# Ternary weight quantisation: scale each weight into the low end of fp8 in one Vector pass, recover the sign at the PSUM evacuation, and adjust the related scalars, semaphores and waits

A Trainium2 kernel in raw Bass, reviewed for correctness before it was run.

## The reference

~~~python
import numpy as np
import jax
import jax.numpy as jnp
def _softmax(x, axis=-1):
    return jax.nn.softmax(x, axis=axis)
def _gelu(x):
    return jax.nn.gelu(x, approximate=True)
def _silu(x):
    return jax.nn.silu(x)
def _sigmoid(x):
    return jax.nn.sigmoid(x)
def _layernorm(x, axis=-1, eps=1e-05):
    m = jnp.mean(x, axis=axis, keepdims=True)
    v = jnp.var(x, axis=axis, keepdims=True)
    return (x - m) / jnp.sqrt(v + eps)
def _scatter_add(tgt, idx, src, axis=0):
    return tgt.at[idx].add(src)
def _segment_sum(src, seg, n):
    return jax.ops.segment_sum(src, seg, n)
kernel_name = 'mk_adaln_ffn_d1_seqx_r4_18b7fc'
def setup_inputs(seed: int=0):
    np.random.seed(seed)
    _w = jnp.asarray
    def _rec_inputs():
        import jax
        import jax.numpy as jnp
        _rk = jax.random.key(seed)
        x = -0.000125 + 0.9999 * jax.random.normal(jax.random.fold_in(_rk, 1), (64, 64, 1024), jnp.float32)
        _lenS = 64 - jax.random.randint(jax.random.fold_in(_rk, 7), (64,), 0, max(1, 64 // 4) + 1, jnp.int32)
        _lenS2 = 64 - jax.random.randint(jax.random.fold_in(_rk, 8), (64,), 0, max(1, 64 // 4) + 1, jnp.int32)
        cond_128 = 0.0061147 + 1.02565 * jax.random.normal(jax.random.fold_in(_rk, 11), (64, 128), jnp.float32)
        return (x, cond_128)
    x, cond_128 = _rec_inputs()
    def _L0_cond_setup():
        import jax, jax.numpy as jnp
        import numpy as np
        K = 8
        T = 1.0
        D_EMBD = 128
        IN_C = 64
        OUT_C = 64
        BS = 32
        H = 1024
        HID = 128
        key = jax.random.key(seed)
        ks = jax.random.split(key, 10)
        s = lambda fan_in: 1.0 / np.sqrt(fan_in)
        return {'x': jax.random.normal(ks[0], (BS, IN_C, H), dtype=jnp.float32), 'embedding': jax.random.normal(ks[1], (BS, D_EMBD), dtype=jnp.float32), 'W0': jax.random.normal(ks[2], (D_EMBD, HID), dtype=jnp.float32) * s(D_EMBD), 'b0': jnp.zeros((HID,), dtype=jnp.float32), 'W1': jax.random.normal(ks[3], (HID, HID), dtype=jnp.float32) * s(HID), 'b1': jnp.zeros((HID,), dtype=jnp.float32), 'W2': jax.random.normal(ks[4], (HID, K), dtype=jnp.float32) * s(HID), 'b2': jnp.zeros((K,), dtype=jnp.float32), 'weight': jax.random.normal(ks[5], (K, OUT_C, IN_C, 1), dtype=jnp.float32) * s(IN_C), 'bias_k': jax.random.normal(ks[6], (K, OUT_C), dtype=jnp.float32) * 0.1}
    _L0_cond_all = _L0_cond_setup()
    _L0_cond_in = {k: v for k, v in _L0_cond_all.items() if k in ('W0', 'b0', 'W1', 'b1', 'W2', 'b2', 'weight', 'bias_k')}
    del _L0_cond_all
    def _L0_ffn_setup():
        import jax, jax.numpy as jnp
        import numpy as np
        EPS = 1e-05
        def _bitlinear(x, w):
            scale = jnp.mean(jnp.abs(w))
            q = jnp.round(jnp.clip(w / (scale + EPS), -1.0, 1.0))
            deq = q * scale
            return x @ deq.T
        key = jax.random.key(seed)
        k1, k2, k3, k4 = jax.random.split(key, 4)
        B, S, H, I = (4, 512, 1024, 2752)
        return {'hidden_states': jax.random.normal(k1, (B, S, H), dtype=jnp.float32), 'w_gate': jax.random.normal(k2, (I, H), dtype=jnp.float32) * 0.02, 'w_up': jax.random.normal(k3, (I, H), dtype=jnp.float32) * 0.02, 'w_down': jax.random.normal(k4, (H, I), dtype=jnp.float32) * 0.02}
    _L0_ffn_all = _L0_ffn_setup()
    _L0_ffn_in = {k: v for k, v in _L0_ffn_all.items() if k in ('w_gate', 'w_up', 'w_down')}
    del _L0_ffn_all
    return {'x': x, 'cond_128': cond_128, 'L0_cond_W0': _L0_cond_in['W0'], 'L0_cond_b0': _L0_cond_in['b0'], 'L0_cond_W1': _L0_cond_in['W1'], 'L0_cond_b1': _L0_cond_in['b1'], 'L0_cond_W2': _L0_cond_in['W2'], 'L0_cond_b2': _L0_cond_in['b2'], 'L0_cond_weight': _L0_cond_in['weight'], 'L0_cond_bias_k': _L0_cond_in['bias_k'], 'L0_ffn_w_gate': _L0_ffn_in['w_gate'], 'L0_ffn_w_up': _L0_ffn_in['w_up'], 'L0_ffn_w_down': _L0_ffn_in['w_down']}
def reference(x, cond_128, L0_cond_W0, L0_cond_b0, L0_cond_W1, L0_cond_b1, L0_cond_W2, L0_cond_b2, L0_cond_weight, L0_cond_bias_k, L0_ffn_w_gate, L0_ffn_w_up, L0_ffn_w_down):
    import jax
    import jax.numpy as jnp
    def _L0_cond_ref(x, embedding, W0, b0, W1, b1, W2, b2, weight, bias_k):
        import jax, jax.numpy as jnp
        import numpy as np
        K = 8
        T = 1.0
        D_EMBD = 128
        IN_C = 64
        OUT_C = 64
        BS = 32
        H = 1024
        HID = 128
        h = jax.nn.gelu(embedding @ W0 + b0, approximate=False)
        h = jax.nn.gelu(h @ W1 + b1, approximate=False)
        att = jax.nn.softmax((h @ W2 + b2) / T, axis=-1)
        agg_w = jnp.einsum('bk,koi->boi', att, weight[..., 0])
        agg_b = att @ bias_k
        out = jnp.einsum('boi,bih->boh', agg_w, x) + agg_b[:, :, None]
        return out
    def _L0_ffn_ref(hidden_states, w_gate, w_up, w_down):
        import jax, jax.numpy as jnp
        import numpy as np
        EPS = 1e-05
        def _bitlinear(x, w):
            scale = jnp.mean(jnp.abs(w))
            q = jnp.round(jnp.clip(w / (scale + EPS), -1.0, 1.0))
            deq = q * scale
            return x @ deq.T
        gate = _bitlinear(hidden_states, w_gate)
        up = _bitlinear(hidden_states, w_up)
        inter = gate * up
        out = _bitlinear(inter, w_down)
        return out
    x = x + _L0_ffn_ref(_L0_cond_ref(x, cond_128, L0_cond_W0, L0_cond_b0, L0_cond_W1, L0_cond_b1, L0_cond_W2, L0_cond_b2, L0_cond_weight, L0_cond_bias_k), L0_ffn_w_gate, L0_ffn_w_up, L0_ffn_w_down)
    return x
_drawn_inputs = setup_inputs
def setup_inputs(seed=0):
    import zlib
    import numpy as np
    out = dict(_drawn_inputs(seed))
    spreads = {'L0_cond_b0': (0.0, 0.8), 'L0_cond_b1': (0.0, 2.0), 'L0_cond_b2': (0.0, 2.0)}
    factors = {'cond_128': 7.162,
     'L0_cond_W0': 6.831,
     'L0_cond_W1': 6.348,
     'L0_cond_W2': 6.016,
     'L0_cond_weight': 2.848,
     'L0_cond_bias_k': 8.0,
     'L0_ffn_w_gate': 2.936,
     'L0_ffn_w_up': 2.809,
     'L0_ffn_w_down': 2.813}
    for name, (base, spread) in spreads.items():
        noise = np.random.default_rng([zlib.crc32(name.encode()), seed]).standard_normal(out[name].shape)
        drawn = base * np.exp(spread * noise) if base else spread * noise
        out[name] = jnp.asarray(drawn.astype(out[name].dtype))
    for name, factor in factors.items():
        out[name] = (out[name] * factor).astype(out[name].dtype)
    return out
~~~

## The kernel before

This version passed the check below.

Parts that the change does not touch are left out, as marked.

~~~python
import concourse.bass as bass
from concourse import mybir
from contextlib import ExitStack
def adaln_ternary_ffn(nc: bass.Bass, x, cond, w0, b0, w1, b1, w2, b2, wk, bias_k, w_gate, w_up, w_down, out):
    f32, bf16, f16, f8, i32 = (mybir.dt.float32, mybir.dt.bfloat16, mybir.dt.float16,
                               mybir.dt.float8e4, mybir.dt.int32)
    ALU, ACT, AX = mybir.AluOpType, mybir.ActivationFunctionType, mybir.AxisListType
    P = 128
    B, C, H = x.shape
    F = w_gate.shape[0]
    NK = wk.shape[0]
    EPS = 1e-5
    TOK = 512
    NT = TOK // P
    NC = B * C // TOK
    BC = TOK // C
    KH = H // P
    FT = F // P
    FR = F - FT * P
    assert FR == 64 and C == 64
    GU = 2 * FT + 1
    UP = FT + 1
    HB = H // TOK
    DN = NT * HB
    OO = P // NK
    OG = C // OO
    CT = 1024
    DP = -(-F // CT)
    L1_LOG = 13
    PROD = 2.0 ** -15
    EXPONENT = 0x7F800000
    NG, ND = FT + 1, KH * DP
    NQ = 2 * NG + ND
    tiles = []
    for w, order in ((w_gate, range(NG)), (w_up, [FT, *range(FT)])):
        for f in order:
            rows = min(P, F - f * P)
            tiles.append((w[f * P:f * P + rows, :], rows, H))
    for r in range(KH):
        for m in range(DP):
            cols = min(CT, F - m * CT)
            tiles.append((w_down[r * P:(r + 1) * P, m * CT:m * CT + cols], P, cols))
    SLOTS = ([("xr", t) for t in range(4)] + [("raw", 0)], [("wd", i) for i in range(5)],
             [("wu", i) for i in range(5)], [("inter", i) for i in range(3, 10)], [("ys", i) for i in range(4)])
    base, wd, wu, it, yy = SLOTS
    loads = []
    loads += [(n, True, True, s) for n, s in enumerate(wd + base + it + wu)]
    loads += [(NG + m, True, False, s) for m, s in zip((19, 20, 21), wd)]
    held = wd[3:] + base + wd[:3] + yy + [("prod", 0)] + it[3:]
    loads += [(NG + m, True, True, s) for m, s in zip([*range(4, 19), *range(4)], held)]
    loads += [(NG + m, False, True, s) for m, s in zip((19, 20, 21), held)]
    HOLD = 9
    loads += [(2 * NG + n, True, False, (base[1:] + wd[:3])[i % 7]) for i, n in enumerate(range(HOLD, ND))]
    last = yy + [base[4], base[3], base[1], base[2], base[0]]
    loads += [(2 * NG + n, True, True, s) for n, s in enumerate(last)]
    loads += [(2 * NG + n, False, True, last[(n - HOLD) % HOLD]) for n in range(HOLD, ND)]
    def hidden(n):
        return n if n < NG else (n - 1) % NG
# ... lines 59 to 61 left out
    SUM_DVE = (0, 1, 7, 10, 17, 20)
# ... lines 63 to 66 left out
    NM = 4
    SCD = 3
    HALF = TOK // 2
    KQ = KH // 2
    NPR = FT // 2
    NS = NPR + 1
    RING = 3
    BLK = KQ * P
    PART = 7 * BLK
    FIRST = 2
    A11, A21, A12, A22, S1, S2, S3, S4 = range(8)
    GRP = NPR // 2
    NCB = 2 * NPR + 1 + NPR
    OPERAND = {"P1": A11, "P6": S2, "P5": S1, "P2": A12, "P7": S3, "P4": A22, "P3": S4}
    SLOT = {"P1": 0, "P2": 1, "P4": 2, "P5": 3, "P6": 4, "P7": 5, "P3": 6}
    QUADS = ("P1", 0), ("P1", 1), ("P5", 0), ("P6", 0), ("P6", 1), ("P5", 1), ("P7", 0), ("P7", 1)
    DOWN = (QUADS + (("P4", 0), ("P4", 1), ("P3", 0), ("P2", 0), ("P2", 1), ("P3", 1)),
            QUADS + (("D", 0), ("D", 1), ("P4", 0), ("P4", 1), ("P3", 0), ("P2", 0), ("P2", 1), ("P3", 1)))
    ND2 = len(DOWN[0]) + len(DOWN[1])
    CHAIN = {"P1": "B", "P6": "B", "P7": "B", "P4": "B", "P2": "B", "P5": "C", "P3": "C", "D": "D"}
    AFTER = {"P6": "P1", "P7": "P6", "P4": "P7", "P2": "P4", "P3": "P5"}
    OUT = {"P1": (0, 0), "P2": (0, 0), "P6": (0, 1), "P3": (0, 1), "P4": (2, 0), "P7": (2, 1), "P5": (2, 1), "D": (2, 1)}
    BLOCK = {"P1": 0, "P6": 1, "P5": 2, "P2": 3, "P7": 4, "P4": 5, "P3": 6}
# ... lines 90 to 118 left out
    with ctx:
        def sb(name, shape, dt):
            return ctx.enter_context(nc.sbuf_tensor(name, shape, dt))
        def sem(name):
            return ctx.enter_context(nc.semaphore(name))
# ... lines 124 to 129 left out
        yp = sb("yp", [P, KH, 2, TOK], f16)
        ys = sb("ys", [P, KH, TOK], f32)
        xa = sb("xa", [P, NT, H], f32)
        xr = sb("xr", [P, NT, H], f32)
        aT = sb("aT", [P, B // 2, C], f32)
        ablk = sb("ablk", [P, NT, P], f32)
        biasb = sb("biasb", [B, C], f32)
        bbc = sb("bbc", [P, TOK], f32)
        prod = sb("prod", [P, 2, TOK], f32)
        g_r = sb("g_r", [P, TOK], f32)
        hi_r = sb("hi_r", [P, TOK], f16)
        ab = sb("ab", [P, 2, TOK], bf16)
        l1 = sb("l1", [P, TOK], bf16)
        p2 = sb("p2", [P, TOK], f32)
        p2b = l1[0:1, :]
        scl = bbc
        raw5 = sb("raw5", [P, CT], f32)
        msk = sb("msk", [P, NM, CT], f8)
        junk = msk[:, :, :].rearrange("p m n -> p (m n)").bitcast(bf16)
        identb = sb("identb", [P, P], bf16)
        onesb = sb("onesb", [P, P], bf16)
        ones = sb("ones", [P, P], f32)
        attT = sb("attT", [NK, B], f32)
        biask = sb("biask", [NK, C], f32)
        wsum = sb("wsum", [P, ND], f32)
        tot = sb("tot", [P, 3], f32)
        mean = sb("mean", [P, 3], f32)
        thr = sb("thr", [P, 3], f32)
        nthr = sb("nthr", [P, 3], f32)
        kk = sb("kk", [P, 3], f32)
        p2t = sb("p2t", [P, NT], f32)
        osc = sb("osc", [P, NT], f32)
        def slot(which, i):
            if which == "xr":
                return xr[:, i, :]
            if which == "raw":
                return raw5[:, :]
            if which == "prod":
                return prod[:, :, :].rearrange("p a n -> p (a n)")
            if which == "inter":
                return inter[:, 2 * i:2 * i + 2, :].rearrange("p a n -> p (a n)")
            if which == "ys":
                return ys[:, 2 * i:2 * i + 2, :].rearrange("p a n -> p (a n)")
            w = {"wu": wuT, "wd": wdT}[which][:, :, :].rearrange("p a n -> p (a n)")
            return w[:, i * 4 * CT:(i + 1) * 4 * CT].bitcast(f32)
        def raw(e):
            n, _, _, s = loads[e]
            return slot(*s)[0:tiles[n][1], 0:tiles[n][2]]
        def part(f, i):
            return inter[:, f, :].bitcast(f16)[:, i * TOK:(i + 1) * TOK]
        def early(n):
            return inter[:, n, :]
        w0_sb, w1_sb = early(0)[:, 0:P], early(0)[:, P:2 * P]
        w2_sb = early(0)[:, 2 * P:2 * P + NK]
        b0_sb, b1_sb = early(0)[:, 272:273], early(0)[:, 273:274]
        b2_sb = early(0)[0:B, 280:280 + NK]
# ... lines 186 to 196 left out
        attd = inter[:, 4:6, :].rearrange("p h (o b) -> p h o b", b=B // 2)
        def agg_copy(copy, h, g, done):
            half = B // 4
            src = ps[g][:, :].rearrange("p (o t e) -> p o t e", o=OO, e=2)
            dst = aT[:, :, :].rearrange("p t (o g) -> p o t g", g=OG)
            for e in range(2):
                copy(dst[e * C:(e + 1) * C, :, h * half:(h + 1) * half, g],
                     src[e * C:(e + 1) * C, :, :, e]).then_inc(done, 1)
        def bias_row(c):
            return biasd[bass.ds(c * BC, BC), :].rearrange("b o -> (b o)").unsqueeze(0).broadcast_to([P, TOK])
# ... lines 207 to 209 left out
        ps = [ctx.enter_context(nc.psum_tensor(f"ps{i}", [P, TOK], f32)) for i in range(8)]
        GUB, DNB, YB = ps[0:4], ps[4:6], ps[6:8]
        PB, PC, PA, WRB = (ps[0], ps[1]), (ps[2], ps[3]), ps[4], ps[5]
        DBANK = ({"B": (ps[5], ps[4]), "C": (ps[0], ps[2])},
                 {"B": (ps[1], ps[4]), "C": (ps[3], ps[5]), "D": (ps[0], ps[2])})
        wcomb = nc.dram_tensor("wcomb", [NS, 2, P, PART // 4], f32).ap()
        dcomb = nc.dram_tensor("dcomb", [NPR, P, PART // 4], f32).ap()
        biasd = nc.dram_tensor("biasd", [B, C], f32).ap()
# ... lines 218 to 245 left out
        PAIRW = PART * 2 // 4
# ... lines 247 to 261 left out
        ps8 = [p[:, :].bitcast(f8) for p in ps]
        def quantised(n):
            rows, cols = tiles[n][1:]
            src, buf = raw(q_load[n]), msk[0:rows, n % NM, :]
            both = cols // (2 * P) * 2 * P
            parts = [(src[:, 0:both].rearrange("p (i c) -> p i c", i=2),
                      buf[:, 0:both].rearrange("p (c i) -> p i c", i=2))]
            if cols > both:
                parts.append((src[:, both:cols], buf[:, both:2 * cols - both].rearrange("p (c i) -> p i c", i=2)[:, 0, :]))
            return parts
        s_cond = sem("s_cond")
        s_cond2 = sem("s_cond2")
        s_cond3 = sem("s_cond3")
        s_ident0 = sem("s_ident0")
        s_ident = sem("s_ident")
        s_pe = sem("s_pe")
        s_cv = sem("s_cv")
        s_ca = sem("s_ca")
        s_agg = sem("s_agg")
        s_aggv = sem("s_aggv")
        s_agg1 = sem("s_agg1")
        slots = sorted({s for _, _, _, s in loads})
        s_raw = {s: sem(f"s_raw_{s[0]}{s[1]}") for s in slots}
        s_sum_act = sem("s_sum_act")
        s_sum_dve = sem("s_sum_dve")
        s_tot = sem("s_tot")
        s_totm = sem("s_totm")
        s_mean = sem("s_mean")
        s_thr = sem("s_thr")
        s_gtv = sem("s_gtv")
        s_q = sem("s_q")
        s_t = sem("s_t")
        s_te = sem("s_te")
        s_x = sem("s_x")
        s_xr = sem("s_xr")
        s_ablk = sem("s_ablk")
        s_bb = sem("s_bb")
        s_bbv = sem("s_bbv")
        s_bst = sem("s_bst")
        s_bias = sem("s_bias")
        s_y = sem("s_y")
        s_yv = sem("s_yv")
        s_abs = sem("s_abs")
        s_l1 = sem("s_l1")
        s_norm = sem("s_norm")
        s_pos = sem("s_pos")
        s_p2 = sem("s_p2")
        s_p2b = sem("s_p2b")
        s_scl = sem("s_scl")
        s_p2T = sem("s_p2T")
        s_p2v = sem("s_p2v")
        s_osc = sem("s_osc")
        s_ysc = sem("s_ysc")
        s_yscp = sem("s_yscp")
        s_yhi = sem("s_yhi")
        s_ylo = sem("s_ylo")
        s_gu = sem("s_gu")
# ... lines 319 to 361 left out
        def _(sp):
# ... lines 363 to 380 left out
            for e, (n, _, _, s) in enumerate(loads):
                if e in small:
                    for dst, src in small[e][1]:
                        sp.dma_start(dst, src).then_inc(small[e][0], 16)
                if e == 4:
                    load_x(0)
                if s in last_in:
                    n0, _, quant, _ = loads[last_in[s]]
                    if quant:
                        sp.wait_ge(s_q, n0 + 1)
                    else:
                        act, count = sum_count(summed.index(last_in[s]))
# ... lines 393 to 400 left out
            load_x(1)
            sp.wait_ge(s_q, NQ)
            load_bias(1)
            store(0)
# ... lines 405 to 410 left out
            def ring_load(p):
                at = (p % RING) * 2 * PART
                if p < NPR:
                    dst = wg_flat[:, at:at + 2 * PART].bitcast(f32).rearrange("p (h n) -> p h n", h=2)
                    sp.dma_start(dst, wcomb[p].rearrange("h p n -> p h n")).then_inc(s_ring[p % RING], 16)
                else:
                    sp.dma_start(wg_flat[:, at:at + PART].bitcast(f32), wcomb[p, 0]).then_inc(s_ring[p % RING], 16)
# ... lines 418 to 421 left out
            def down_load(g):
                dst = wd_flat[:, 0:GRP * PART].bitcast(f32).rearrange("p (q n) -> p q n", q=GRP)
                sp.dma_start(dst, dcomb[g * GRP:(g + 1) * GRP].rearrange("q p n -> p q n")).then_inc(s_wd, 16)
            def pairs(c):
                for p in range(RING, NS):
                    sp.wait_ge(s_m3, NS * (c - FIRST) + p - RING + 1)
# ... lines 428 to 462 left out
        def raw_arrived(eng, e):
            s = loads[e][3]
            eng.wait_ge(s_raw[s], 16 * sum(x[3] == s for x in loads[:e + 1]))
        @block.gpsimd
        def _(pool):
# ... lines 468 to 499 left out
        def _(pe):
# ... lines 501 to 619 left out
            def product(c, p, what):
# ... lines 621 to 661 left out
                for h in range(2 if p < NPR else 1):
                    out = bank[:, h * HALF:(h + 1) * HALF]
                    for k in range(KQ):
                        w = ring(p, h, BLOCK[what], k)
                        for i in range(2):
                            last = nc.tensor.matmul(out, w, operand(i, OPERAND[what])[:, k, :],
                                                    start=(start and h + k + i == 0), stop=(k == KQ - 1 and i == 1),
                                                    skip_group_check=True)
                last.then_inc(s_done[what], 1)
            def rest(c):
                waited(c)
                for k in range(KH):
                    for i in range(2):
                        last = mm(WRB[:, :].rearrange("p (t n) -> p t n", t=2), wrT[:, k, :], both_halves(i, k),
                                  start=(k + i == 0), stop=(k == KH - 1 and i == 1))
                last.then_inc(s_wr, 1)
            def leftover(bank, t, n, start):
                cols, rows = slice(n * TOK, (n + 1) * TOK), slice(t * P, (t + 1) * P)
# ... lines 680 to 683 left out
            def down_group(c, g, more):
                n, done = NS * (c - FIRST), DN * FIRST + ND2 * (c - FIRST) + g * len(DOWN[0])
                for d, (what, j) in enumerate(DOWN[g]):
# ... lines 687 to 710 left out
                    else:
# ... lines 712 to 721 left out
                        if g and what in ("P2", "P3", "P4"):
                            last = leftover(bank, OUT[what][0] + j, OUT[what][1], False)
                    last.then_inc(s_dn, 1)
                    if more and g and d == 4:
                        norms_T(c + 1)
# ... lines 727 to 740 left out
            for what, n in order0:
# ... lines 742 to 745 left out
                elif what == "G":
                    if n == 0:
                        pe.wait_ge(s_te, 1)
                    else:
                        pe.wait_ge(s_te, n + 1)
                    group(0, n)
                elif what == "U":
                    pe.wait_ge(s_te, NG + n + 1)
                    group(0, FT + n)
            for k in range(KH):
# ... lines 756 to 763 left out
            chunk(1, True)
            def pairs(c, more):
                for p in range(NS):
                    if p == GRP + 1:
# ... lines 768 to 790 left out
        def _(act):
# ... lines 792 to 798 left out
            def hi_y(c, k):
                if isinstance(c, int) and c == 0 and k >= SCD:
                    act.wait_ge(s_yscp, k - SCD + 1)
                else:
                    act.wait_ge(s_ysc, KH * c + k + 1 - (0 if isinstance(c, int) and c == 0 else KH - SCD))
                nc.scalar.copy(yp[:, k, 0, :], ys[:, k, :]).then_inc(s_yhi, 1)
            def residual(c, t):
                act.wait_ge(s_x, 16 * (c + 1))
                if isinstance(c, int) and c == 0:
                    act.wait_ge(s_q, 1 + max(n for n, e in q_load.items() if loads[e][3] == ("xr", t)))
                else:
                    act.wait_ge(s_st[t], 16 * HB * c)
                nc.scalar.copy(xr[:, t, :], xa[:, t, :]).then_inc(s_xr, 1)
            def raw_sum(i):
                e = summed[i]
# ... lines 814 to 822 left out
                nc.scalar.activation(dst[0:rows, 0:tiles[n][2]], raw(e), ACT.Abs,
                                     accum_out=wsum[0:rows, col:col + 1]).then_inc(s_sum_act, 1)
            act.wait_ge(s_pe, 2)
            nc.scalar.activation(h1, ps[1][:, 0:B], ACT.Gelu, bias=b0_sb).then_inc(s_ca, 1)
            act.wait_ge(s_pe, 3)
            nc.scalar.activation(h2, ps[2][:, 0:B], ACT.Gelu, bias=b1_sb).then_inc(s_ca, 1)
            act.wait_ge(s_cv, 3)
            nc.scalar.activation(ex, lg, ACT.Exp, bias=nmx, accum_out=esum).then_inc(s_ca, 1)
            raw_sum(2)
            act.wait_ge(s_bb, 1)
            nc.scalar.copy(biasb[:, :], ps[6][0:B, 0:C]).then_inc(s_bbv, 1)
            raw_sum(3)
            act.wait_ge(s_bbv, 1)
            nc.scalar.dma_start(biasd, biasb[:, :]).then_inc(s_bst, 16)
            act.wait_ge(s_bst, 16)
            nc.scalar.dma_start(bbc[:, :], bias_row(0)).then_inc(s_bias, 16)
            def copy_T(n):
                act.wait_ge(s_t, n + 1)
                bank = ps8[4 + n % 2]
                pairs = bank[:, 0:KH * P].rearrange("p (q f i) -> p i q f", f=P, i=2)
                def blocks(dst):
                    return dst.rearrange("p (i q) f -> p i q f", i=2)
                if n < 2 * NG:
                    f = hidden(n)
                    if f < FT:
                        dst = (wgT, wuT)[n // NG][:, :, f * P:(f + 1) * P]
                    else:
                        dst = wrT[:, :, (n // NG) * FR:(n // NG + 1) * FR]
                    rows = tiles[n][1]
                    nc.scalar.copy(blocks(dst), pairs[:, :, :, 0:rows], saturate=False).then_inc(s_te, 1)
                    return
                r, m = divmod(n - 2 * NG, DP)
                f0, nf = m * (CT // P), min(CT // P, FT - m * (CT // P))
                last = nc.scalar.copy(blocks(wdT[:, f0:f0 + nf // 2 * 2, r * P:(r + 1) * P]),
                                      pairs[:, :, 0:nf // 2, :], saturate=False)
                if f0 + nf == FT:
                    nc.scalar.copy(wdT[:, FT - 1, r * P:(r + 1) * P], pairs[:, 0, nf // 2, :], saturate=False)
                    for h in range(2):
                        last = nc.scalar.copy(wdT[h * FR:(h + 1) * FR, FT, r * P:(r + 1) * P],
                                              pairs[0:FR, 0, nf // 2 + 1, :], saturate=False)
                last.then_inc(s_te, 1)
            for n in (4, 5, 6, 8, 9):
                raw_sum(n)
            for k, n in enumerate((11, 12, 13, 14, 15, 16, 18, 19)):
                magnitudes(0, k)
                raw_sum(n)
            raw_sum(21)
            for g in range(OG):
                act.wait_ge(s_agg, OG + g + 1)
                agg_copy(nc.scalar.copy, 1, g, s_agg1)
            for k in range(KH):
                hi_y(0, k)
            copy_T(0)
            def gate(c, f):
                act.wait_ge(s_gu, GU * c + f + 1)
                if f == 0 and not (isinstance(c, int) and c == 0):
                    act.wait_ge(s_dn, DN * c)
                if isinstance(c, int) and c == 0:
                    for n, e in q_load.items():
                        if loads[e][3] == ("inter", f // 2):
                            act.wait_ge(s_q, n + 1)
                nc.scalar.copy(inter[:, f, :], GUB[f % 4][:, :]).then_inc(s_gv, 1)
            def up(c, u):
                if u == 0:
                    act.wait_ge(s_gu, GU * c + FT + 1)
                    if isinstance(c, int) and c == 0:
                        before = [n for what, n in order0[:order0.index(("U", 0))] if what == "S"]
                        act.wait_ge(s_sum_act, sum(on_act[:max(before) + 1]))
                    nc.scalar.copy(g_r[C:P, :], GUB[FT % 4][0:C, :]).then_inc(s_gr, 1)
                    act.wait_ge(s_uv, UP * c + 1)
                    nc.scalar.copy(hi_r[C:P, :], prod[C:P, 0, :]).then_inc(s_hir, 1)
                    nc.scalar.copy(inter_r[0:C, :], prod[C:P, 0, :]).then_inc(s_uhi, 1)
                else:
                    act.wait_ge(s_uv, UP * c + u + 1)
                    nc.scalar.copy(part(u - 1, 0), prod[:, u % 2, :]).then_inc(s_uhi, 1)
            for what, n in order0:
                if what == "T" and n:
# ... lines 900 to 922 left out
            def hi_quarters(c):
                act.wait_ge(s_ysc, KH * c + SCD)
                for s in range(8):
                    if s >= S1:
                        act.wait_ge(s_sy, 4 * (c - FIRST) + {S1: 1, S2: 3, S3: 3, S4: 4}[s])
                    nc.scalar.copy(operand(0, s), quarter(s)).then_inc(s_yhi, 1)
            chunk(1, True)
            def width(p):
                return TOK if p < NPR else HALF
            def copy_p1(c, p):
                n, w = NS * (c - FIRST) + p, width(p)
                act.wait_ge(s_m1, n + 1)
                if p or not (isinstance(c, int) and c == FIRST):
                    act.wait_ge(s_c11, n)
                nc.scalar.copy(t1[:, 0:w], PB[p % 2][:, 0:w]).then_inc(s_t1, 1)
            def copy_p16(c, p):
                n, w = NS * (c - FIRST) + p, width(p)
                act.wait_ge(s_m6, n + 1)
                if p >= 2:
                    act.wait_ge(s_c12, n - 1)
                nc.scalar.copy(q6[p % 2][:, 0:w], PB[p % 2][:, 0:w]).then_inc(s_q6, 1)
            def copy_p167(c, p):
                n, w = NS * (c - FIRST) + p, width(p)
                act.wait_ge(s_m7, n + 1)
                if p:
                    act.wait_ge(s_c22, n)
                nc.scalar.copy(q67[:, 0:w], PB[p % 2][:, 0:w]).then_inc(s_q67, 1)
            def gate21(c, p):
                act.wait_ge(s_m4, NS * (c - FIRST) + p + 1)
                if p:
                    act.wait_ge(s_i21, NS * (c - FIRST) + p)
                elif not (isinstance(c, int) and c == FIRST):
                    act.wait_ge(s_last, c - FIRST)
                nc.scalar.copy(g21, PB[p % 2][:, 0:HALF]).then_inc(s_g21, 1)
            def hi_blocks(c, p):
                act.wait_ge(s_i12, NPR * (c - FIRST) + p + 1)
                nc.scalar.copy(pair_parts(p, 0, 0, 3), blocks4[p % 2][:, HALF:4 * HALF]).then_inc(s_hiA, 1)
            def hi_sums(c, p):
                act.wait_ge(s_sums, 4 * (NPR * (c - FIRST) + p) + 4)
                nc.scalar.copy(pair_parts(p, 0, 3, 4), sums).then_inc(s_hiS, 1)
            def hi_rest(c):
                act.wait_ge(s_wr, c - FIRST + 1)
                nc.scalar.copy(g_r[C:P, :], WRB[0:C, :]).then_inc(s_gr, 1)
                act.wait_ge(s_uvr, c - FIRST + 1)
                nc.scalar.copy(hi_r[C:P, :], blocks4[0][C:P, TOK:2 * TOK]).then_inc(s_hir, 1)
                nc.scalar.copy(inter_r[0:C, :], blocks4[0][C:P, TOK:2 * TOK]).then_inc(s_uhi, 1)
            def pairs(c, more):
                for p in range(NS):
                    copy_p1(c, p)
# ... lines 972 to 985 left out
                act.wait_ge(s_last, c - FIRST + 1)
                nc.scalar.copy(f_last[0], blocks4[0][:, 0:TOK]).then_inc(s_uhi, 1)
                if more:
                    hi_quarters(c + 1)
# ... lines 990 to 994 left out
        def _(dve):
            V = nc.vector
# ... lines 997 to 1005 left out
            dve.wait_ge(s_pe, 4)
            V.tensor_tensor(lg, ps[3][0:B, 0:NK], b2_sb, ALU.add).then_inc(s_cv, 1)
            dve.wait_ge(s_cv, 2)
            V.tensor_reduce(nmx, lg, AX.X, ALU.max, negate=True).then_inc(s_cv, 1)
            dve.wait_ge(s_ca, 3)
            V.reciprocal(rsum, esum).then_inc(s_cv, 1)
            dve.wait_ge(s_cv, 4)
            V.tensor_scalar(att, ex, rsum, None, ALU.mult).then_inc(s_cv, 1)
            V.tensor_reduce(mask, ident.rearrange("p (k o) -> p o k", o=OO), AX.X, ALU.add).then_inc(s_cv, 1)
            dve.wait_ge(s_cv, 5)
            V.tensor_copy(attr.rearrange("b (k o) -> b k o", o=OO),
# ... lines 1017 to 1022 left out
            for h in range(2):
                V.tensor_tensor(attd[:, h, :, :],
                                attrT[:, h * B // 2:(h + 1) * B // 2].unsqueeze(1).broadcast_to([P, OO, B // 2]),
                                mask.unsqueeze(2).broadcast_to([P, OO, B // 2]), ALU.mult).then_inc(s_cv, 1)
            for g in range(OG):
                dve.wait_ge(s_agg, g + 1)
# ... lines 1029 to 1034 left out
            def conv(c, k):
                dve.wait_ge(s_y, KH * c + k + 1)
                if k == 0:
                    dve.wait_ge(s_bias, 16 * (c + 1))
                    if not (isinstance(c, int) and c == 0):
                        dve.wait_ge(s_yhi, KH * c)
                        dve.wait_ge(s_ylo, KH * c)
                V.tensor_tensor(ys[:, k, :], YB[k % 2][:, :], bbc[:, :], ALU.add).then_inc(s_yv, 1)
                if k >= 1:
                    add_l1(c, k - 1)
                if k == KH - 1:
                    add_l1(c, k)
            def add_l1(c, k):
# ... lines 1048 to 1052 left out
                else:
                    dve.wait_ge(s_l1, KH * c + k)
                    V.tensor_tensor(l1[:, :], l1[:, :], ab[:, k % 2, :], ALU.add).then_inc(s_l1, 1)
            def scales(c):
                dve.wait_ge(s_norm, c + 1)
                V.tensor_scalar(p2[:, :], YB[0][:, :], 2.0 ** -60, None, ALU.max).then_inc(s_pos, 1)
                dve.wait_ge(s_pos, c + 1)
                V.tensor_scalar(p2[:, :].bitcast(i32), p2[:, :].bitcast(i32), EXPONENT, None,
                                ALU.bitwise_and).then_inc(s_p2, 1)
                dve.wait_ge(s_p2, c + 1)
                V.tensor_scalar(scl[:, :].bitcast(i32), p2[:, :].bitcast(i32), -1.0,
                                float((2 * 127 + L1_LOG) << 23), ALU.mult, ALU.add).then_inc(s_scl, 1)
                V.tensor_copy(p2b[:, :], p2[0:1, :]).then_inc(s_p2b, 1)
                dve.wait_ge(s_scl, c + 1)
            def scale_y(c, k):
                V.tensor_tensor(ys[:, k, :], ys[:, k, :], scl[:, :], ALU.mult).then_inc(s_ysc, 1)
            def split_y(c, k):
                dve.wait_ge(s_yhi, KH * c + k + 1)
                V.tensor_tensor(yp[:, k, 1, :], ys[:, k, :], yp[:, k, 0, :], ALU.subtract).then_inc(s_ylo, 1)
            def out_scales(c):
                dve.wait_ge(s_p2T, c + 1)
                V.tensor_copy(p2t[:, :], YB[1][:, 0:NT]).then_inc(s_p2v, 1)
            def out_scales2(c):
                dve.wait_ge(s_p2v, c + 1)
                dve.wait_ge(s_kk, 3)
                V.scalar_tensor_tensor(osc[:, :], p2t[:, :], kk[:, 2:3], p2t[:, :],
                                       ALU.mult, ALU.mult).then_inc(s_osc, 1)
            def partition_sums(m, n):
                i = (NG, 2 * NG, NQ)[m]
                dve.wait_ge(s_sum_act, sum(on_act[:i]))
                dve.wait_ge(s_sum_dve, i - sum(on_act[:i]))
                V.tensor_reduce(tot[:, m:m + 1], wsum[:, 0:n], AX.X, ALU.add).then_inc(s_tot, 1)
            def threshold(m):
                dve.wait_ge(s_totm, m + 1)
                V.tensor_scalar(mean[:, m:m + 1], YB[0][:, 0:1], 1.0 / (F * H), None, ALU.mult).then_inc(s_mean, 1)
                dve.wait_ge(s_mean, m + 1)
                V.tensor_scalar(nthr[:, m:m + 1], mean[:, m:m + 1], EPS, -0.5, ALU.add, ALU.mult)
                V.tensor_scalar(thr[:, m:m + 1], mean[:, m:m + 1], EPS, 0.5, ALU.add, ALU.mult).then_inc(s_thr, 1)
                dve.wait_ge(s_thr, m + 1)
            def quantise(n):
                m, e = min(n // NG, 2), q_load[n]
                rows = tiles[n][1]
                raw_arrived(dve, e)
                if n >= NM:
                    dve.wait_ge(s_t, n - NM + 1)
                for src, dst in quantised(n):
                    last = V.tensor_scalar(dst, src, thr[0:rows, m:m + 1], None, ALU.is_gt, saturate=False)
                last.then_inc(s_gtv, 1)
                dve.wait_ge(s_gtv, n + 1)
                for src, dst in quantised(n):
                    last = V.scalar_tensor_tensor(dst, src, nthr[0:rows, m:m + 1], dst, ALU.is_lt, ALU.subtract,
                                                  saturate=False)
                last.then_inc(s_q, 1)
            def weight_scales():
                V.tensor_scalar(kk[:, 0:1], mean[:, 0:1], -(2.0 ** -(2 * L1_LOG)) / PROD, None, ALU.mult).then_inc(s_kk, 1)
                dve.wait_ge(s_kk, 1)
                V.tensor_tensor(kk[:, 1:2], kk[:, 0:1], mean[:, 1:2], ALU.mult).then_inc(s_kk, 1)
                dve.wait_ge(s_kk, 2)
                V.tensor_tensor(kk[:, 2:3], kk[:, 1:2], mean[:, 2:3], ALU.mult).then_inc(s_kk, 1)
            def product(c, u):
                dve.wait_ge(s_gu, GU * c + FT + u + 1)
                if u >= 2:
                    dve.wait_ge(s_uhi, UP * c + u - 1)
                    dve.wait_ge(s_ulo, UP * c + u - 1)
                elif not (isinstance(c, int) and c == 0):
                    dve.wait_ge(s_uhi, UP * c)
                    dve.wait_ge(s_ulo, UP * c)
                bank = GUB[(FT + u) % 4]
                if u == 0:
                    dve.wait_ge(s_gr, c + 1)
                    V.scalar_tensor_tensor(prod[C:P, 0, :], bank[C:P, :], PROD, g_r[C:P, :],
                                           ALU.mult, ALU.mult).then_inc(s_uv, 1)
                else:
                    dve.wait_ge(s_gv, FT * c + u)
                    V.scalar_tensor_tensor(prod[:, u % 2, :], bank[:, :], PROD, inter[:, u - 1, :],
                                           ALU.mult, ALU.mult).then_inc(s_uv, 1)
            def split(c, u):
                if u == 0:
                    dve.wait_ge(s_hir, c + 1)
                    dve.wait_ge(s_uhi, UP * c + 1)
                    if not (isinstance(c, int) and c == 0):
                        dve.wait_ge(s_dn, DN * c)
                    V.tensor_tensor(inter_r[C:P, :], prod[C:P, 0, :], hi_r[C:P, :], ALU.subtract).then_inc(s_ulo, 1)
                else:
                    dve.wait_ge(s_uhi, UP * c + u + 1)
                    V.tensor_tensor(part(u - 1, 1), prod[:, u % 2, :], part(u - 1, 0),
                                    ALU.subtract).then_inc(s_ulo, 1)
            def output(c, d):
                t, n = d // HB, d % HB
                dve.wait_ge(s_dn, DN * c + d + 1)
                if n == 0:
                    dve.wait_ge(s_xr, NT * c + t + 1)
                cols = slice(n * TOK, (n + 1) * TOK)
                V.scalar_tensor_tensor(xr[:, t, cols], DNB[d % 2][:, :], osc[:, t:t + 1], xr[:, t, cols],
                                       ALU.mult, ALU.add).then_inc(s_o, 1)
            for k in range(KH):
                conv(0, k)
# ... lines 1150 to 1190 left out
            def combine(i):
# ... lines 1192 to 1200 left out
                if i < 2:
                    dve.wait_ge(s_te, NQ)
                else:
                    dve.wait_ge(s_wst[i % 2], 16 * (i // 2))
                V.tensor_tensor(st[:, 2, :, :], b12, b11, ALU.subtract, saturate=False).then_inc(s_cmb, 1)
                V.tensor_tensor(st[:, 4, :, :], b22, b12, ALU.subtract, saturate=False)
                dve.wait_ge(s_cmb, 2 * i + 1)
                V.tensor_tensor(st[:, 1, :, :], b22, st[:, 2, :, :], ALU.subtract, saturate=False).then_inc(s_cmb, 1)
                for b, src in ((0, b11), (3, b21), (6, b22)):
                    V.tensor_copy(st[:, b, :, :].bitcast(f16), src.bitcast(f16))
                dve.wait_ge(s_cmb, 2 * i + 2)
                V.tensor_tensor(st[:, 5, :, :], b21, st[:, 1, :, :], ALU.subtract, saturate=False).then_inc(s_comb, 1)
            def lo_quarter(c, s):
                dve.wait_ge(s_yhi, KH * c + s + 1)
                V.tensor_tensor(operand(1, s), quarter(s), operand(0, s), ALU.subtract).then_inc(s_ylo, 1)
            def sum_quarter(c, s):
                if s == S1:
                    dve.wait_ge(s_ysc, KH * c + SCD)
                    dve.wait_ge(s_ulo, UP * FIRST + 2 * (c - FIRST))
                    V.tensor_tensor(quarter(S1), quarter(A21), quarter(A22), ALU.add).then_inc(s_sy, 1)
                elif s == S3:
                    dve.wait_ge(s_sy, 4 * (c - FIRST) + 1)
                    dve.wait_ge(s_ylo, KH * c + A21 + 1)
                    V.tensor_tensor(quarter(S3), quarter(A11), quarter(A21), ALU.subtract).then_inc(s_sy, 1)
                elif s == S2:
                    dve.wait_ge(s_sy, 4 * (c - FIRST) + 2)
                    V.tensor_tensor(quarter(S2), quarter(S1), quarter(A11), ALU.subtract).then_inc(s_sy, 1)
                else:
                    dve.wait_ge(s_sy, 4 * (c - FIRST) + 3)
                    dve.wait_ge(s_ylo, KH * c + A12 + 1)
                    V.tensor_tensor(quarter(S4), quarter(A12), quarter(S2), ALU.subtract).then_inc(s_sy, 1)
            def outputs(c, more):
                output(c, 0)
# ... lines 1234 to 1288 left out
            def c11(c, p):
# ... lines 1290 to 1296 left out
                elif later(c):
                    dve.wait_ge(s_last, c - FIRST)
                V.tensor_tensor(rr if p < NPR else g21, PA[:, 0:w], t1[:, 0:w], ALU.add).then_inc(s_c11, 1)
            def i11(c, p):
                dve.wait_ge(s_c11, NS * (c - FIRST) + p + 1)
# ... lines 1302 to 1448 left out
_INS = ['x', 'cond_128', 'L0_cond_W0', 'L0_cond_b0', 'L0_cond_W1', 'L0_cond_b1', 'L0_cond_W2', 'L0_cond_b2',
        'L0_cond_weight', 'L0_cond_bias_k', 'L0_ffn_w_gate', 'L0_ffn_w_up', 'L0_ffn_w_down']
_OUTS = [((64, 64, 1024), 'float32')]
def kernel(**inputs):
# ... lines 1453 to 1458 left out
    for name in _INS:
        a = _np.ascontiguousarray(inputs[name])
        arrays[f"in_{name}_dram"] = a
        args.append(nc.dram_tensor(f"in_{name}_dram", a.shape, _mybir.dt.from_np(a.dtype), kind="ExternalInput").ap())
    for i, (shape, dtype) in enumerate(_OUTS):
        dt = _mybir.dt.from_np(_np.dtype(dtype))
        args.append(nc.dram_tensor(f"out_{i}_dram", shape, dt, kind="ExternalOutput").ap())
# ... lines 1466 to 1469 left out
~~~

## The change

The change halves the Vector work per weight tile. Two threshold comparisons become one multiplication by `-QUANTUM / (mean + EPS)`, with the store to fp8 doing the round-to-integer in steps of 2^-9. The Scalar engine, which already evacuates the transposed tiles from PSUM, applies `ACT.Sign` instead of a copy and so restores -1, 0 or +1. Because the wait between the two old passes disappears, the first use of `prod` as a product buffer gets its own wait on `s_q`.

~~~diff
--- before.py
+++ after.py
@@ -27,8 +27,9 @@
     CT = 1024
     DP = -(-F // CT)
     L1_LOG = 13
     PROD = 2.0 ** -15
+    QUANTUM = 2.0 ** -9
     EXPONENT = 0x7F800000
     NG, ND = FT + 1, KH * DP
     NQ = 2 * NG + ND
     tiles = []
@@ -153,10 +154,10 @@
         biask = sb("biask", [NK, C], f32)
         wsum = sb("wsum", [P, ND], f32)
         tot = sb("tot", [P, 3], f32)
         mean = sb("mean", [P, 3], f32)
-        thr = sb("thr", [P, 3], f32)
-        nthr = sb("nthr", [P, 3], f32)
+        unit = sb("unit", [P, 3], f32)
+        per_unit = sb("per_unit", [P, 3], f32)
         kk = sb("kk", [P, 3], f32)
         p2t = sb("p2t", [P, NT], f32)
         osc = sb("osc", [P, NT], f32)
         def slot(which, i):
@@ -286,10 +287,10 @@
         s_sum_dve = sem("s_sum_dve")
         s_tot = sem("s_tot")
         s_totm = sem("s_totm")
         s_mean = sem("s_mean")
-        s_thr = sem("s_thr")
-        s_gtv = sem("s_gtv")
+        s_unit = sem("s_unit")
+        s_per = sem("s_per")
         s_q = sem("s_q")
         s_t = sem("s_t")
         s_te = sem("s_te")
         s_x = sem("s_x")
@@ -848,19 +849,20 @@
                         dst = (wgT, wuT)[n // NG][:, :, f * P:(f + 1) * P]
                     else:
                         dst = wrT[:, :, (n // NG) * FR:(n // NG + 1) * FR]
                     rows = tiles[n][1]
-                    nc.scalar.copy(blocks(dst), pairs[:, :, :, 0:rows], saturate=False).then_inc(s_te, 1)
+                    nc.scalar.activation(blocks(dst), pairs[:, :, :, 0:rows], ACT.Sign, saturate=False).then_inc(s_te, 1)
                     return
                 r, m = divmod(n - 2 * NG, DP)
                 f0, nf = m * (CT // P), min(CT // P, FT - m * (CT // P))
-                last = nc.scalar.copy(blocks(wdT[:, f0:f0 + nf // 2 * 2, r * P:(r + 1) * P]),
-                                      pairs[:, :, 0:nf // 2, :], saturate=False)
+                last = nc.scalar.activation(blocks(wdT[:, f0:f0 + nf // 2 * 2, r * P:(r + 1) * P]),
+                                            pairs[:, :, 0:nf // 2, :], ACT.Sign, saturate=False)
                 if f0 + nf == FT:
-                    nc.scalar.copy(wdT[:, FT - 1, r * P:(r + 1) * P], pairs[:, 0, nf // 2, :], saturate=False)
+                    nc.scalar.activation(wdT[:, FT - 1, r * P:(r + 1) * P], pairs[:, 0, nf // 2, :], ACT.Sign,
+                                         saturate=False)
                     for h in range(2):
-                        last = nc.scalar.copy(wdT[h * FR:(h + 1) * FR, FT, r * P:(r + 1) * P],
-                                              pairs[0:FR, 0, nf // 2 + 1, :], saturate=False)
+                        last = nc.scalar.activation(wdT[h * FR:(h + 1) * FR, FT, r * P:(r + 1) * P],
+                                                    pairs[0:FR, 0, nf // 2 + 1, :], ACT.Sign, saturate=False)
                 last.then_inc(s_te, 1)
             for n in (4, 5, 6, 8, 9):
                 raw_sum(n)
             for k, n in enumerate((11, 12, 13, 14, 15, 16, 18, 19)):
@@ -1085,24 +1087,20 @@
             def threshold(m):
                 dve.wait_ge(s_totm, m + 1)
                 V.tensor_scalar(mean[:, m:m + 1], YB[0][:, 0:1], 1.0 / (F * H), None, ALU.mult).then_inc(s_mean, 1)
                 dve.wait_ge(s_mean, m + 1)
-                V.tensor_scalar(nthr[:, m:m + 1], mean[:, m:m + 1], EPS, -0.5, ALU.add, ALU.mult)
-                V.tensor_scalar(thr[:, m:m + 1], mean[:, m:m + 1], EPS, 0.5, ALU.add, ALU.mult).then_inc(s_thr, 1)
-                dve.wait_ge(s_thr, m + 1)
+                V.tensor_scalar(unit[:, m:m + 1], mean[:, m:m + 1], EPS, -1.0 / QUANTUM, ALU.add, ALU.mult).then_inc(s_unit, 1)
+                dve.wait_ge(s_unit, m + 1)
+                V.reciprocal(per_unit[:, m:m + 1], unit[:, m:m + 1]).then_inc(s_per, 1)
+                dve.wait_ge(s_per, m + 1)
             def quantise(n):
                 m, e = min(n // NG, 2), q_load[n]
                 rows = tiles[n][1]
                 raw_arrived(dve, e)
                 if n >= NM:
                     dve.wait_ge(s_t, n - NM + 1)
                 for src, dst in quantised(n):
-                    last = V.tensor_scalar(dst, src, thr[0:rows, m:m + 1], None, ALU.is_gt, saturate=False)
-                last.then_inc(s_gtv, 1)
-                dve.wait_ge(s_gtv, n + 1)
-                for src, dst in quantised(n):
-                    last = V.scalar_tensor_tensor(dst, src, nthr[0:rows, m:m + 1], dst, ALU.is_lt, ALU.subtract,
-                                                  saturate=False)
+                    last = V.tensor_scalar(dst, src, per_unit[0:rows, m:m + 1], None, ALU.mult, saturate=False)
                 last.then_inc(s_q, 1)
             def weight_scales():
                 V.tensor_scalar(kk[:, 0:1], mean[:, 0:1], -(2.0 ** -(2 * L1_LOG)) / PROD, None, ALU.mult).then_inc(s_kk, 1)
                 dve.wait_ge(s_kk, 1)
@@ -1118,8 +1116,10 @@
                     dve.wait_ge(s_uhi, UP * c)
                     dve.wait_ge(s_ulo, UP * c)
                 bank = GUB[(FT + u) % 4]
                 if u == 0:
+                    if isinstance(c, int) and c == 0:
+                        dve.wait_ge(s_q, 1 + max(n for n, e in q_load.items() if loads[e][3] == ("prod", 0)))
                     dve.wait_ge(s_gr, c + 1)
                     V.scalar_tensor_tensor(prod[C:P, 0, :], bank[C:P, :], PROD, g_r[C:P, :],
                                            ALU.mult, ALU.mult).then_inc(s_uv, 1)
                 else:
~~~

## The check

The check is the build for the chip, then a run in the instruction-level simulator with its race detector on. The run must end, and the outputs must be finite and agree with the reference within bounds. The ways it can end:

A. it passes
B. a data race: two accesses to the same memory (SBUF, PSUM or DRAM) that nothing orders, a PSUM bank conflict among them
C. a semaphore race: a wait that different increments can meet, or an increment or clear that is not ordered with a wait and can change what the wait sees
D. deadlock or hang: instructions wait on each other for ever, whether the build finds the cycle, the simulator stops, or the run times out
E. NaN or inf turns up in an output or on the way
F. wrong values: finite, but they differ from the reference by more than the check allows
G. a read of memory that was never written or still holds another tile's data, or an access out of bounds
H. the build refuses the kernel: no space, an operand or instruction that the hardware rules do not allow, or a check of the builder such as low-precision accumulation
I. the chip stops the program with an error

## The review, before the run

**Rounding trick (highest risk).** `unit` is `(mean + EPS) * -512` and `per_unit` is its reciprocal, so the stored value is `-w / (mean + EPS) * 2^-9`.
- With a 3-bit mantissa and bias 7, the smallest fp8e4 subnormal is 2^-9. The store therefore rounds `w / (mean + EPS)` to an integer in that range.
- A magnitude above 0.5 becomes at least one quantum. Exactly 0.5 ties to even and gives 0, as `jnp.round` does.
- Larger ratios stay far below overflow, and `Sign` reduces them to 1, which replaces the clip.
- The old code stored `(w < nthr) - (w > thr)`, which is also `-q`. The negative factor in `kk[:, 0:1]` therefore still fits.
- Reciprocal and multiply rounding can move only weights within a few fp32 ulps of the threshold, a negligible number.
- This depends on the simulator keeping fp8 subnormals and converting directly from fp32.

**Transpose of packed bytes.** `quantised` interleaves two fp8 bytes, and `copy_T` separates them again through `i=2`.
- If the hidden transpose moves these pairs as bf16, as `identb` suggests, the old byte pair (low 0x38, high 0x00) was already the bf16 subnormal 0x0038. The passing version therefore needed subnormals preserved.
- The new pairs have high bytes near 0x00 or 0x80, so no NaN or infinity pattern arises.
- The new byte 0x80 is -0. If an identity product turns 0x8000 into 0x0000, the sign result is still zero.

**Evacuation.** `ACT.Sign` uses the same access patterns as the copy, including the 64-partition shift into `wdT[h * FR:(h + 1) * FR, ...]`. `activation` without a bias is already used for `ACT.Abs`. Whether it takes `saturate=False` cannot be seen, though the sibling `copy` does. Outputs are again ±1 or 0, so `combine` and its f16-bitcast copies see harmless bytes.

**Scalars.** `mean`, `unit` and `per_unit` are chained by waits on `s_mean`, `s_unit` and `s_per` at `m + 1`. Each gets one increment per `threshold(m)`. `weight_scales` reads only `mean`.

**`msk`.** Reuse still waits for `s_t` at `n - NM + 1`, and PE still reads after `s_q`. On a 704-column tail tile only the second instruction increments `s_q`. The old second pass had the same form. The unwritten `i=1` bytes there are old tile bytes, as before, and are not evacuated.

**Same-engine hazards once `s_gtv` is gone.** The question is which Vector writes can follow a quantise read of the same raw slot.
- `prod`: it is entry 14 of `held`, so it holds up tile `m = 18`, tile 40. The new line waits for `s_q >= 41`. The old kernel could be right only if `quantise(40)` precedes `product(0, 0)`, so the wait depends on an earlier instruction and cannot deadlock. `product(0, 1)` follows it in program order.
- `ys`: `conv(1, 0)` waits for `s_bias >= 32`. The second bias load follows `sp.wait_ge(s_q, NQ)`, so every quantise is done.
- `xr`: `output` waits for `s_xr`, and `residual` waits for the slot's `s_q`.
- `inter`: `gate` waits for every tile of slot `f // 2`. `product` waits for `s_gv`, and `split` follows through `s_uhi`.
- `wd` and `wu`: the evacuation writes them after `s_t`, which follows `s_q`.
- `combine` waits for `s_te >= NQ` before its first writes.
- Raw reload: SP waits for `s_q` at `n0 + 1`, and that increment still follows the last read.

**Other incidental ordering.** `osc` is written by Vector and read by `output`. The consumer of `s_osc` is in omitted lines, so an explicit wait there is assumed. `kk`, `p2t` and `prod` show explicit waits.

**Space and semaphores.** Two [P, 3] tensors replace two, and two semaphores replace two. No bank assignment changes.

The place that deserves the least trust is the fp8 subnormal store in `quantise`, together with `Sign` on the result. Next is any hidden Vector ordering that leaned on `s_gtv`.

Chances: A 85%, B 5%, C 0.5%, D 1%, E 0.5%, F 4%, G 0.5%, H 3%, I 0.5%.

Forecast: A

## The result

The version passed the check.

## An earlier try

An earlier version of this change failed with a data race:

~~~text
RaceCondition: Single-core race (core 0)
WRITE(prod) without proper synchronization with prior op READ(prod) which is DVE instruction #115, but this WRITE is only synchronized with DVE instructions through #114.
Prior Instruction I-10506 : DVE TensorScalarPtr wait:S[s_t]>=37 out=[dt.float8e4@msk_set:[[4096, 128], [1, 2], [2, 512]]] in=[dt.float32@prod_set:[[1024, 128], [1, 1024]], dt.float32@per_unit_set+1:[[3, 128], [1, 1]]] op0=AluOpType.mult reverse0=False op1=AluOpType.bypass reverse1=False apply_transpose=False is_tensor_scalar_addr=False is_scalar_tensor_tensor=False is_tensor_tensor_scan=False negate_second_output=False  update:S[s_q]++1
Current Instruction I-10522 : DVE TensorScalarPtr wait:S[s_gr]>=1 out=[dt.float32@prod_set+65536:[[1024, 64], [1, 512]]] in=[dt.float32@ps1_set+32768:[[512, 64], [1, 512]], 0.000030517578125, dt.float32@g_r_set+32768:[[512, 64], [1, 512]]] op0=AluOpType.mult reverse0=False op1=AluOpType.mult reverse1=False apply_transpose=False is_tensor_scalar_addr=False is_scalar_tensor_tensor=True is_tensor_tensor_scan=False negate_second_output=False  update:S[s_uv]++1
~~~

From that version to this one:

~~~diff
--- before.py
+++ after.py
@@ -1111,18 +1111,20 @@
                 dve.wait_ge(s_gu, GU * c + FT + u + 1)
                 if u >= 2:
                     dve.wait_ge(s_uhi, UP * c + u - 1)
                     dve.wait_ge(s_ulo, UP * c + u - 1)
                 elif not (isinstance(c, int) and c == 0):
                     dve.wait_ge(s_uhi, UP * c)
                     dve.wait_ge(s_ulo, UP * c)
                 bank = GUB[(FT + u) % 4]
                 if u == 0:
+                    if isinstance(c, int) and c == 0:
+                        dve.wait_ge(s_q, 1 + max(n for n, e in q_load.items() if loads[e][3] == ("prod", 0)))
                     dve.wait_ge(s_gr, c + 1)
                     V.scalar_tensor_tensor(prod[C:P, 0, :], bank[C:P, :], PROD, g_r[C:P, :],
                                            ALU.mult, ALU.mult).then_inc(s_uv, 1)
                 else:
                     dve.wait_ge(s_gv, FT * c + u)
                     V.scalar_tensor_tensor(prod[:, u % 2, :], bank[:, :], PROD, inter[:, u - 1, :],
                                            ALU.mult, ALU.mult).then_inc(s_uv, 1)
             def split(c, u):
                 if u == 0:
~~~

## Why

The earlier try, whose printed difference from this version is one added wait, shows which hazard that wait removes.

**`prod`: raw weight slot, then product buffer.** `loads` uses `("prod", 0)` as a raw slot. FT is 21 and NG is 22. In `held` the slot has index 14, which pairs with `m = 18`, so it holds tile 22 + 18 = 40.

The tool message agrees. The read of `prod` waits for `s_t >= 37`, which is `n - NM + 1` with n = 40, and its scalar is `per_unit_set+1`, which is m = 1. That read is Vector instruction #115. The write that follows is the u = 0 branch of `product`, with output `prod_set+65536`, which is partition 64. It was synchronised only through #114, and program order on the same engine did not count.

The added line is `dve.wait_ge(s_q, 1 + max(n for n, e in q_load.items() if loads[e][3] == ("prod", 0)))`. It asks for 41, and the increment that meets it sits on the read itself. The wait cannot block for ever, since the message shows the read earlier on the same Vector queue. `product(0, 1)` writes the other half of `prod` with no `s_q` wait of its own; Vector has passed the wait for 41 before it gets there.

Dropping the `1 +` would ask for 40, which tile 39's increment meets before the read of tile 40 counts as done. That should bring the same race back (not run).

**Why the version before did not need the line.** Its second pass also read the raw slot, and each later tile waited for its own `s_gtv` count. A later tile's wait would have covered tile 40's read as a side effect. The calls between the two points are left out, so this is an inference.

**The other slots.** SP's reload waits for `s_q` at `n0 + 1` where the old load was quantised. `gate` waits for each quantised tile of slot `f // 2`. `residual` waits for the last quantised tile of its `xr` slot. These name the reads directly and did not depend on `s_gtv`. The detector stopped at `prod` in the earlier try and found nothing in this version.

**Scalars.** `unit` is written with `.then_inc(s_unit, 1)`, then `dve.wait_ge(s_unit, m + 1)` precedes the reciprocal, and `dve.wait_ge(s_per, m + 1)` precedes the first use. The Trainium skill's page "VectorE: DVE Perf Modes" reports that a per-partition scalar used by the very next Vector instruction was read stale on trn2 when no semaphore stood between the two. Without these waits, `unit` or `per_unit` could be read stale (not run).

**Numbers.** The scalar is -2^-9 / (mean + EPS). A step of 2^-9 in the fp8 store rounds the ratio to an integer, and `ACT.Sign` maps every non-zero integer to ±1, which replaces the clip. The sign is the old one: `(w < nthr) - (w > thr)` was also the negated ternary value, and the negative factor in `kk[:, 0:1]` is unchanged.

Two slips would change values (neither run). A QUANTUM of 2^-8 would put the cut at a ratio of 0.25 instead of 0.5. Keeping `copy` in place of `Sign` would leave multiples of 2^-9 where ±1 is expected.

The pass shows that the build accepts `activation` with `saturate=False`, and that the simulator's fp8 store, transpose and `Sign` keep the result within bounds. It does not show how ties at exactly 0.5 round, nor how many weights near the cut differ from the reference.

## On a chip

The pass leaves open whether the chip's Vector store to fp8 keeps and rounds the lowest values as the simulator does, and whether those small values survive the transpose up to `Sign`. Nothing shown settles this. The ScalarE pages describe how a table function is evaluated and give `sign` a tight error budget, but they do not say that this input path was measured.

## The review in hindsight

The forecast was right. The step that the earlier try bears out is the count for `prod`: "it is entry 14 of `held`, so it holds up tile `m = 18`, tile 40. The new line waits for `s_q >= 41`." The message from the earlier try confirms that number through `s_t >= 37`, and that the reading instruction comes earlier on the same queue. The review then went through the other raw slots for Vector writes that might have leaned on `s_gtv`, which was the right search.

One sentence needs care in reading: "`product(0, 1)` follows it in program order." It holds with "it" read as the new wait, because Vector has already passed the `s_q` wait in `product(0, 0)`. Following the read in program order, with no such wait, is what the detector refused in the earlier try.

The statement about fp8 subnormals was marked as dependent on the simulator. The passing comparison supports it there and settles nothing about a chip.

## What to carry to other kernels

When a change removes a pass together with its semaphore, list every later access that the removed wait also ordered, including reuse of the source buffer by the same engine. Program order on one engine did not satisfy the detector here; a wait on the reading instruction's own increment did. Take the wait value from the table that assigns the buffer, and check that the increment meeting it comes from the last read of the buffer, from a later compute instruction or drain of the reading engine, or from an instruction issued behind a wait that already covers that read, and, where the increment and the wait are on one engine, stands ahead of the wait in its queue.
